# A change to a kernel

A Trainium2 kernel in raw Bass. Each change is traced through the code before it is run; then its result is given, and at the end why.

## The inputs

From the reference program:

~~~python
kernel_name = 'mk_hybrid_d1_jaxref_r4_9c7f5c'
~~~

The reference program's inputs, by name, type and shape:

~~~text
L0_attn_a_x: float32 [2, 1024, 512]
L0_attn_a_Wq: float32 [512, 512]
L0_attn_a_bq: float32 [512]
L0_attn_a_Wk: float32 [512, 512]
L0_attn_a_bk: float32 [512]
L0_attn_a_Wv: float32 [512, 512]
L0_attn_a_bv: float32 [512]
L0_attn_a_Wbeta: float32 [512, 4]
L0_attn_a_bbeta: float32 [4]
L0_attn_a_Walpha: float32 [512, 4]
L0_attn_a_balpha: float32 [4]
L0_attn_b_W_q: float32 [512, 512]
L0_attn_b_W_k: float32 [512, 512]
L0_attn_b_W_v: float32 [512, 512]
L0_attn_b_W_o: float32 [512, 512]
L0_ffn_wq_gate: int32 [1408, 512]
L0_ffn_s_gate: float32 [1408]
L0_ffn_wq_up: int32 [1408, 512]
L0_ffn_s_up: float32 [1408]
L0_ffn_wq_down: int32 [512, 1408]
L0_ffn_s_down: float32 [512]
~~~

## The kernel

This version passes the check below. Parts that the changes do not touch are left out, as marked.

~~~python
from contextlib import ExitStack
import concourse.bass as bass
from concourse import mybir
F32 = mybir.dt.float32
F32R = mybir.dt.float32r
BF16 = mybir.dt.bfloat16
I32 = mybir.dt.int32
ALU = mybir.AluOpType
ACT = mybir.ActivationFunctionType
AX = mybir.AxisListType
P = 128
BATCHES = 2
TOKENS = 2048
D = 512
KT = D // P
HEADS = D // P
HID = 1408
JT = HID // P
GT = 4
GROUP = GT * P
BT = 2 * GT
BTOK = BT * P
ZERO_POINT = 128.0
# ... lines 24 to 27 left out
RING = 2
BODIES = [("start", 1, {2: 4}),
# ... lines 30 to 36 stand in the diff
def fills_before(phase, bank):
# ... lines 38 to 46 left out
def hybrid_layer_kernel(nc, x, wq, wk, wv, w_ab, bq, bk, bv, b_ab,
                        wqT, wkT, wvT, wo, gateT, s_gate, upT, s_up, downT, s_down, out):
    base = (nc.sbuf_base + 63) // 64 * 64
    def at(name, offset, cols, dtype=F32):
        return nc.alloc_sbuf_tensor_at(name, [P, cols], dtype, offset=base + offset)
    xres = at("xres", 0, 16 * D)
    codes_gu = at("codes_gu", 32768, 8 * HID, I32)
    w_gu = at("w_gu", 32768, 8 * HID, F32R)
    xt_hi = at("xt_hi", 77824, KT * BTOK, F32R)
    xt_lo = at("xt_lo", 94208, KT * BTOK, F32R)
    R1, W2, CONST = 110592, 143360, 204800
# ... lines 58 to 61 left out
    sg_col = at("sg_col", CONST + 6656, JT)
    su_col = at("su_col", CONST + 6720, JT)
# ... lines 64 to 72 left out
    wqk_hi = at("wqk_hi", R1, 2 * KT * D, F32R)
    wqk_raw = at("wqk_raw", R1 + 16384, 2 * KT * D)
    wqk_lo = at("wqk_lo", R1 + 16384, 2 * KT * D, F32R)
    wv_hi = at("wv_hi", W2, KT * D, F32R)
    wv_raw = at("wv_raw", W2 + 8192, KT * D)
    wv_lo = at("wv_lo", W2 + 8192, KT * D, F32R)
# ... lines 79 to 116 left out
    mask_b = at("mask_b", W2 + 56064, D, BF16)
# ... lines 118 to 142 stand in the diff
    pT_hi = at("pT_hi", W2 + 53248, BTOK, F32R)
    pT_lo = at("pT_lo", W2 + 57344, BTOK, F32R)
    psum = nc.alloc_psum_tensor("psum", [P, 8 * 512], F32)
    def bank(i, n=1):
        return psum[:, i * 512:(i + n) * 512]
    def sem(name):
# ... lines 149 to 155 stand in the diff
    wk_in = sem("wk_in")
# ... lines 157 to 166 stand in the diff
    consts_done = sem("consts_done")
    wa_hi = sem("wa_hi")
    wa_lo = sem("wa_lo")
# ... lines 170 to 184 left out
    gu_ready = sem("gu_ready")
    wd_ready = {"F1": sem("wd1_ready"), "F2": sem("wd2_ready")}
    hid_hi_ready = sem("hid_hi_ready")
    hid_split = sem("hid_split")
    down_done = sem("down_done")
    x_updated = sem("x_updated")
    qk_split = sem("qk_split")
    vo_hi_done = sem("vo_hi_done")
    vo_split = sem("vo_split")
    hi_done = sem("hi_done")
    pT_hi_done = sem("pT_hi_done")
# ... lines 196 to 198 left out
    def a_job(s, i):
        n = 13 * s + i
        return n % 2, n // 2
    def k_job(s, c):
        return a_job(s, 1 if c == 0 else 5 + 2 * c)
    def v_job(s, c):
# ... lines 205 to 211 stand in the diff
        if phase == "start":
            return xres[:, l * D:(l + 1) * D]
# ... lines 214 to 221 left out
        return b * 8 + (LN_BASE[phase] + l)
# ... lines 223 to 228 stand in the diff
            self.eng, self.phase, self.b = eng, phase, b
        def value(self, use):
            return turn(self.phase, use[0], self.b, use[1])
        def free(self, use):
            self.eng.wait_ge(drained[use[0]], self.value(use))
        def full(self, use):
            self.eng.wait_ge(filled[use[0]], self.value(use))
        def read_out(self, use):
            self.eng.wait_ge(drained[use[0]], self.value(use) + 1)
    block = nc.Block()
    def cols(t, i, n=D):
        return t[:, i * n:(i + 1) * n]
    with block as blk:
        @blk.sync
        def _(sp):
            for i in range(8):
                sp.sem_inc(drained[i], 1)
            for s in (hid_split, x_updated):
                sp.sem_inc(s, RING)
            xv = x.rearrange("(g t p) d -> g p t d", p=P, t=GT)
            xs = [xres[:, g * GT * D:(g + 1) * GT * D].rearrange("p (t d) -> p t d", d=D) for g in range(4)]
# ... lines 250 to 256 stand in the diff
            weights(wqk_raw[:, KT * D:2 * KT * D], wk, wk_in)
            sp.dma_start(bk_rows[:, :], bk.partition_broadcast(P)).then_inc(rows_in, 16)
            sp.dma_start(bv_rows[:, :], bv.partition_broadcast(P)).then_inc(rows_in, 16)
            sp.dma_start(ab_bias[:, :], b_ab.partition_broadcast(P)).then_inc(rows_in, 16)
            sp.dma_start(bq_col[:, :], bq).then_inc(rows_in, 16)
            weights(wv_raw[:, :], wv, wv_in)
# ... lines 263 to 294 stand in the diff
                pool.wait_ge(ln_var_done, n + 1)
                nc.gpsimd.tensor_tensor(ln_rstd[:, slot:slot + 1], ln_var[:, slot:slot + 1],
                                        minus_half[:, 0:1], ALU.pow).then_inc(ln_rstd_done, 1)
            nc.gpsimd.memset(wab_raw[:, :], 0.0).then_inc(wab_zero, 1)
# ... lines 299 to 319 left out
            with pool.Fori(0, BATCHES) as b:
# ... lines 321 to 356 left out
                for s in range(2):
# ... lines 358 to 360 left out
                    for c in range(4):
# ... lines 362 to 369 left out
                        elif s == 0:
# ... lines 371 to 381 stand in the diff
                        u = Use(pool, phase, b)
                        u.read_out((4 + t, s))
                        xs = xres[:, bass.ds(b * (BT * D) + (4 * s + t) * D, D)]
                        nc.gpsimd.tensor_tensor(xs, xs, cols(yt, t % 2), ALU.add).then_inc(x_updated, 1)
                    for J in range(2 * JT):
# ... lines 387 to 394 stand in the diff
                            rstd(ln_n(phase, b, l), l % 4)
# ... lines 396 to 401 stand in the diff
                            alone(pool)
# ... lines 403 to 409 stand in the diff
                        add_y(1, t)
            ffn("F1")
            with pool.Fori(0, BATCHES) as b:
# ... lines 413 to 416 left out
        def _(act):
            def split_hi(phase, b, l):
                use = prep_use(phase, l)
                Use(act, phase, b).full(use)
                nc.scalar.activation(xt_tile(xt_hi, prep_col(phase, l)),
                                     bank(use[0]).rearrange("p (k n) -> p k n", k=KT),
                                     ACT.Copy).then_inc(xt_hi_done, 1)
            nc.scalar.preload_act_table_set("natural_log_exp_and_others")
            act.wait_ge(wab_in, 16)
# ... lines 426 to 438 stand in the diff
                    use = a_job(s, 0)
                    u.full(use)
                    nc.scalar.activation(ab_row[0:8, :], bank(use[0])[0:8, :], ACT.Copy).then_inc(drained[use[0]], 1)
# ... lines 442 to 492 left out
                for s in range(2):
                    for c in range(4):
# ... lines 495 to 504 left out
                        if c < 2:
                            split_hi("A", b, 4 * s + 2 * c + 1)
                        if c == 3 and s == 0:
# ... lines 508 to 513 stand in the diff
                        s, j = J // JT, J % JT
                        u.full((0, J))
                        act.wait_ge(drained[1], u.value((1, J)) - 1)
# ... lines 517 to 538 stand in the diff
                u = Use(act, "B", b)
                def high(dst, job):
                    u.full((job % 2, job // 2))
                    nc.scalar.activation(dst, bank(job % 2), ACT.Copy).then_inc(hi_done, 1)
                def softmax(i):
                    u.full((4, i))
                    act.wait_ge(nmax_done, b * 8 + (i + 1))
                    nc.scalar.activation(probs[:, :], bank(4, 2), ACT.Exp, scale=SCALE,
                                         bias=nmax[:, i % 2:i % 2 + 1],
# ... lines 548 to 573 stand in the diff
            def stats(phase, b, l):
# ... lines 575 to 582 left out
            def normalise(phase, b, l):
                n, r = ln_n(phase, b, l), l % 4
                dve.wait_ge(ln_rstd_done, n + 1)
                nc.vector.tensor_scalar(cols(xn, l % 2), prep_x(phase, b, l), ln_mv[:, 2 * r:2 * r + 1],
                                        ln_rstd[:, r:r + 1], ALU.subtract, ALU.mult).then_inc(ln_xn_done, 1)
            def split_lo(phase, b, l):
                use = prep_use(phase, l)
                dve.wait_ge(xt_hi_done, ln_n(phase, b, l) + 1)
                nc.vector.tensor_tensor(xt_tile(xt_lo, prep_col(phase, l)),
                                        bank(use[0]).rearrange("p (k n) -> p k n", k=KT),
                                        xt_tile(xt_hi, prep_col(phase, l)).bitcast(F32),
# ... lines 594 to 599 stand in the diff
                split_lo(phase, b, l0)
                normalise(phase, b, l0 + 2)
                split_lo(phase, b, l0 + 1)
# ... lines 603 to 619 stand in the diff
                u = Use(dve, "A", b)
# ... lines 621 to 689 left out
                def y_out(s, c):
# ... lines 691 to 702 left out
                    nc.vector.tensor_tensor(xs, xs, bank(7), ALU.add).then_inc(drained[7], 1)
                nc.vector.memset(state[:, :], 0.0).then_inc(state_zero, 1)
                k_out(0, 0)
# ... lines 706 to 711 stand in the diff
                for s in range(2):
                    for c in range(4):
# ... lines 714 to 732 left out
                        if c == 0:
# ... lines 734 to 736 left out
                            stats("A", b, l + 2)
# ... lines 738 to 746 stand in the diff
                            alone(dve)
# ... lines 748 to 762 stand in the diff
                    u = Use(dve, phase, b)
                    def residual(s):
# ... lines 765 to 770 stand in the diff
                    for J in range(2 * JT):
# ... lines 772 to 775 left out
                        dve.wait_ge(hid_split, n + 1)
# ... lines 777 to 789 stand in the diff
                            normalise(phase, b, 4 * s + j // 2 - 1)
# ... lines 791 to 800 stand in the diff
                                        ALU.subtract).then_inc(drained[i % 2], 1)
            dve.wait_ge(x_updated, 16 + RING)
            with dve.Fori(0, BATCHES) as b:
# ... lines 804 to 806 left out
                def low(dst, hi, job, k):
                    dve.wait_ge(hi_done, b * 16 + (8 + k + 1))
                    nc.vector.tensor_tensor(dst, bank(job % 2), hi.bitcast(F32),
                                            ALU.subtract).then_inc(drained[job % 2], 1)
                def row_max(i):
                    r = slice(i % 2, i % 2 + 1)
                    u.full((4, i))
                    nc.vector.reduce_max(smax[:, r], bank(4, 2), AX.X).then_inc(smax_done, 1)
                    dve.wait_ge(smax_done, b * 8 + (i + 1))
# ... lines 816 to 853 stand in the diff
        def _(pe):
            def mm(out, lhsT, rhs, start, stop):
                return nc.tensor.matmul(out, lhsT, rhs, start=start, stop=stop)
            def product(out, left, right, ks=KT):
                for k in range(ks):
                    (lh, ll), (rh, rl) = left(k), right(k)
                    mm(out, lh, rh, k == 0, False)
                    mm(out, lh, rl, False, False)
                    last = mm(out, ll, rh, False, k == ks - 1)
                return last
            def pair(hi, lo, a, n):
                return hi[:, a:a + n], lo[:, a:a + n]
            def turn_tile(phase, b, l):
                use = prep_use(phase, l)
                pe.wait_ge(ln_xn_done, ln_n(phase, b, l) + 1)
                Use(pe, phase, b).free(use)
                for k in range(KT):
                    last = nc.tensor.transpose(bank(use[0])[:, k * P:(k + 1) * P],
                                               xn[:, (l % 2) * D + k * P:(l % 2) * D + (k + 1) * P], ident[:, :])
                last.then_inc(filled[use[0]], 1)
            def xt(k, col, n):
                return pair(xt_hi, xt_lo, k * BTOK + col, n)
# ... lines 876 to 879 left out
            with pe.Fori(0, BATCHES) as b:
# ... lines 881 to 888 left out
                def logits_turned(s):
# ... lines 890 to 892 left out
                    for c in range(4):
                        last = nc.tensor.transpose(bank(3)[:, 8 * c:8 * c + 8], ab_row[0:8, c * P:(c + 1) * P],
                                                   ident[0:8, 0:8])
# ... lines 896 to 914 stand in the diff
                def log_sums(s):
# ... lines 916 to 918 left out
                    mm(bank(3)[:, 16:32], ones[:, :], g_la[:, :], True, True).then_inc(filled[3], 1)
# ... lines 920 to 976 left out
                for s in range(2):
                    for c in range(4):
# ... lines 979 to 997 left out
# ... lines 998 to 1005 stand in the diff
                    u.free((3, 0))
                    def up(J, out, w0):
                        s, j = J // JT, J % JT
                        u.free((out, J))
                        for k in range(KT):
# ... lines 1011 to 1013 left out
                            last = mm(bank(out), w, xl, False, k == KT - 1)
                        last.then_inc(filled[out], 1)
# ... lines 1016 to 1027 stand in the diff
                        if j < JT - 1:
                            last.then_inc(down_done, 1)
                    for J in range(2 * JT):
                        s, j = J // JT, J % JT
                        if J == JT:
                            u.free((2, 2))
# ... lines 1034 to 1043 stand in the diff
            for bnk in (2, 3):
# ... lines 1045 to 1047 left out
            for i in range(4):
                um.free((i % 2, i // 2))
                product(bank(i % 2), lambda k: pair(qk_hi, qk_lo, k * D + i * P, P),
                        lambda k: pair(qk_hi, qk_lo, (KT + k) * D, D)).then_inc(filled[i % 2], 1)
# ... lines 1052 to 1077 stand in the diff
                        last = product(bank(4 + half), lambda k: pair(aT_hi, aT_lo, k * GROUP + (i % 4) * P, P),
                                       lambda k: xt(k, half * GROUP, GROUP))
                    last.then_inc(filled[4], 1)
                def turn_probs(i):
                    u.read_out((4, i))
                    u.free((2, i))
                    for t in range(BT):
# ... lines 1085 to 1123 stand in the diff
    import concourse.bacc as bacc
# ... lines 1125 to 1150 left out
~~~

## The check

Each version is built for the chip and then run in the instruction-level simulator with its race detector on. The run must end, and the outputs must be finite and agree with the reference within bounds. A version can fail by a data race, a semaphore race, a deadlock, NaN or inf, wrong values, a read of memory that it has not written, or a refusal by the build. The simulator fills memory that was never written with NaN and refuses most reads of bytes that still belong to an earlier tile.

## Change 1, to the kernel above

~~~diff
--- before.py
+++ after.py
@@ -30,7 +30,7 @@
           ("A", 2, {0: 13, 1: 13, 2: 8, 3: 12, 4: 8, 5: 16, 6: 8, 7: 8}),
           ("F1", 2, {0: 22, 1: 22, 2: 4, 3: 4, 4: 2, 5: 2, 6: 2, 7: 2}),
           ("mid", 1, {0: 4, 1: 4}),
-          ("B", 2, {0: 12, 1: 12, 2: 8, 4: 8, 6: 4, 7: 4}),
+          ("B", 2, {0: 10, 1: 10, 2: 8, 4: 8, 6: 6, 7: 6}),
           ("F2", 2, {0: 22, 1: 22, 2: 4, 3: 4, 4: 2, 5: 2, 6: 2, 7: 2})]
 LN_BASE = {"start": 0, "A": 4, "F1": 20, "B": 36, "F2": 52}
 FFN_BASE = {"F1": 0, "F2": 1}
@@ -118,25 +118,28 @@
     wab_hi = at("wab_hi", W2 + 57088, KT * P, F32R)
     wab_raw = at("wab_raw", W2 + 59136, KT * P)
     wab_lo = at("wab_lo", W2 + 59136, KT * P, F32R)
-    codes_d = {"F1": at("codes_d1", R1, JT * D, I32), "F2": at("codes_d2", W2, JT * D, I32)}
-    w_d = {"F1": at("w_d1", R1, JT * D, F32R), "F2": at("w_d2", W2, JT * D, F32R)}
+    codes_d = {"F1": at("codes_d1", R1, JT * D, I32), "F2": at("codes_d2", W2 + 16384, JT * D, I32)}
+    w_d = {"F1": at("w_d1", R1, JT * D, F32R), "F2": at("w_d2", W2 + 16384, JT * D, F32R)}
     silu = at("silu", W2 + 40960, 2 * GROUP)
     hid = at("hid", W2 + 45056, 2 * GROUP)
-    hid_hi = at("hid_hi", W2 + 49152, 2 * GROUP, F32R)
-    hid_lo = at("hid_lo", W2 + 53248, 2 * GROUP, F32R)
+    hid_hi = {"F1": at("hid_hi1", W2 + 32768, 4 * GROUP, F32R), "F2": at("hid_hi2", W2, 4 * GROUP, F32R)}
+    hid_lo = at("hid_lo", W2 + 49152, 4 * GROUP, F32R)
     yt = at("yt", W2 + 57344, 2 * D)
     qk_hi = at("qk_hi", W2, 2 * KT * D, F32R)
     qk_raw = at("qk_raw", W2 + 16384, 2 * KT * D)
     qk_lo = at("qk_lo", W2 + 16384, 2 * KT * D, F32R)
-    vo_hi = at("vo_hi", R1, 2 * KT * D, F32R)
-    vo_raw = at("vo_raw", R1 + 16384, 2 * KT * D)
-    vo_lo = at("vo_lo", R1 + 16384, 2 * KT * D, F32R)
+    wvT_raw = at("wvT_raw", R1, KT * D)
+    wvT_lo = at("wvT_lo", R1, KT * D, F32R)
+    wvT_hi = at("wvT_hi", R1 + 8192, KT * D, F32R)
+    wo_hi = at("wo_hi", R1 + 16384, KT * D, F32R)
+    wo_raw = at("wo_raw", R1 + 24576, KT * D)
+    wo_lo = at("wo_lo", R1 + 24576, KT * D, F32R)
     g_hi = at("g_hi", W2 + 32768, KT * D, F32R)
     g_lo = at("g_lo", W2 + 40960, KT * D, F32R)
-    wvo_hi = at("wvo_hi", W2, KT * D, F32R)
-    wvo_lo = at("wvo_lo", W2 + 8192, KT * D, F32R)
-    aT_hi = at("aT_hi", W2 + 16384, KT * GROUP, F32R)
-    aT_lo = at("aT_lo", W2 + 24576, KT * GROUP, F32R)
+    aT_hi = at("aT_hi", W2, KT * GROUP, F32R)
+    aT_lo = at("aT_lo", W2 + 8192, KT * GROUP, F32R)
+    wvo_hi = at("wvo_hi", W2 + 16384, KT * D, F32R)
+    wvo_lo = at("wvo_lo", W2 + 24576, KT * D, F32R)
     v_hi = at("v_hi", R1, BT * D, F32R)
     v_lo = at("v_lo", R1 + 16384, BT * D, F32R)
     probs = at("probs", W2 + 49152, BTOK)
@@ -149,7 +152,7 @@
         return nc.alloc_semaphore(name)
     filled = [sem(f"psum_filled{i}") for i in range(8)]
     drained = [sem(f"psum_drained{i}") for i in range(8)]
-    x_in = sem("x_in")
+    x_in = [sem(f"x_in{t}") for t in range(GT)]
     x_rest_in = sem("x_rest_in")
     wab_zero = sem("wab_zero")
     wab_in = sem("wab_in")
@@ -157,10 +160,13 @@
     wv_in = sem("wv_in")
     wq_in = sem("wq_in")
     rows_in = sem("rows_in")
+    cols_in = sem("cols_in")
     gu_in = sem("gu_in")
     qk_in = sem("qk_in")
-    vo_in = sem("vo_in")
+    wvT_in = sem("wvT_in")
+    wo_in = sem("wo_in")
     d_in = {"F1": sem("d1_in"), "F2": sem("d2_in")}
+    d1_mid_in = sem("d1_mid_in")
     sd_in = sem("sd_in")
     x_out = sem("x_out")
     consts_set = sem("consts_set")
@@ -205,7 +211,7 @@
         return a_job(s, 2 if c == 0 else 6 + 2 * c)
     PREP = {"start": lambda l: (2, l), "A": lambda l: (2, l), "F1": lambda l: (2 + l % 2, l // 2),
             "F2": lambda l: (2 + l % 2, l // 2),
-            "B": lambda l: ((l if l < 4 else 16 + l) % 2, (l if l < 4 else 16 + l) // 2)}
+            "B": lambda l: (6 + l % 2, l // 2) if l < 4 else (l % 2, 6 + l // 2)}
     def prep_use(phase, l):
         return PREP[phase](l)
     def prep_x(phase, b, l):
@@ -223,6 +229,8 @@
     waits_alone = sem("waits_alone")
     def alone(eng):
         eng.sem_inc(waits_alone, 1)
+    def pT(i):
+        return (aT_hi[:, 0:BTOK], aT_lo[:, 0:BTOK]) if i == BT - 1 else (pT_hi[:, :], pT_lo[:, :])
     other_batch = [None]
     class Use:
         def __init__(self, eng, phase, b):
@@ -250,7 +258,8 @@
             def weights(dst, src, s):
                 sp.dma_start(dst.rearrange("p (k n) -> p k n", k=src.shape[0] // P),
                              src.rearrange("(k p) n -> p k n", p=P)).then_inc(s, 16)
-            sp.dma_start(xs[0], xv[0]).then_inc(x_in, 16)
+            for t in range(GT):
+                sp.dma_start(xres[:, t * D:(t + 1) * D], x[t * P:(t + 1) * P, :]).then_inc(x_in[t], 16)
             sp.wait_ge(wab_zero, 1)
             wab = wab_raw[:, :].rearrange("p (k n) -> p k n", k=KT)
             sp.dma_start(wab[:, :, 0:2 * HEADS], w_ab.rearrange("(k p) n -> p k n", p=P)).then_inc(wab_in, 16)
@@ -263,32 +272,32 @@
             weights(wqk_raw[:, 0:KT * D], wq, wq_in)
             for g in range(1, 4):
                 sp.dma_start(xs[g], xv[g]).then_inc(x_rest_in, 16)
-            sp.dma_start(sg_col[:, :], s_gate).then_inc(rows_in, 16)
-            sp.dma_start(su_col[:, :], s_up).then_inc(rows_in, 16)
+            sp.dma_start(sg_col[:, :], s_gate).then_inc(cols_in, 16)
+            sp.dma_start(su_col[:, :], s_up).then_inc(cols_in, 16)
             weights(codes_gu[:, 0:4 * HID], gateT, gu_in)
             weights(codes_gu[:, 4 * HID:8 * HID], upT, gu_in)
             use = Use(sp, "A", 1)
-            for bnk in (0, 1):
-                use.full((bnk, 12))
-            weights(codes_d["F1"][:, :], downT, d_in["F1"])
+            for h in (2, 3):
+                use.full(a_job(1, 3 + h))
+            weights(codes_d["F1"][:, 0:4 * D], downT[0:4 * P, :], d_in["F1"])
+            weights(codes_d["F1"][:, 8 * D:JT * D], downT[8 * P:JT * P, :], d_in["F1"])
+            use.full(k_job(1, 3))
+            weights(codes_d["F1"][:, 4 * D:8 * D], downT[4 * P:8 * P, :], d1_mid_in)
+            weights(wo_raw[:, :], wo, wo_in)
             use.read_out((7, 7))
             sp.dma_start(sd_rows[:, :], s_down.partition_broadcast(P)).then_inc(sd_in, 16)
             weights(qk_raw[:, 0:KT * D], wqT, qk_in)
             weights(qk_raw[:, KT * D:2 * KT * D], wkT, qk_in)
-            use = Use(sp, "F1", 1)
-            use.full((7, 1))
-            weights(vo_raw[:, 0:KT * D], wvT, vo_in)
-            weights(vo_raw[:, KT * D:2 * KT * D], wo, vo_in)
+            sp.wait_ge(down_done, 20 + 10 + KT)
+            weights(wvT_raw[:, :], wvT, wvT_in)
             use = Use(sp, "B", 1)
-            use.full((0, 9))
-            use.full((1, 9))
-            use.full((4, 7))
+            use.full((0, 7))
+            use.full((1, 7))
             weights(codes_d["F2"][:, :], downT, d_in["F2"])
-            ov = out.rearrange("(g t p) d -> g p t d", p=P, t=GT)
-            for g in range(4):
-                sp.wait_ge(x_updated, RING + 16 + 4 * (g + 1))
-                sp.dma_start(ov[g], xs[g]).then_inc(x_out, 16)
-            sp.wait_ge(x_out, 4 * 16)
+            for t in range(4 * GT):
+                sp.wait_ge(x_updated, RING + 16 + t + 1)
+                sp.dma_start(out[t * P:(t + 1) * P, :], xres[:, t * D:(t + 1) * D]).then_inc(x_out, 16)
+            sp.wait_ge(x_out, 4 * GT * 16)
         @blk.gpsimd
         def _(pool):
             def rstd(n, slot):
@@ -371,11 +380,10 @@
                             scale_k(1, 0)
                             log_steps(1, 0)
             def ffn(phase):
-                nd = 5 if phase == "F1" else 5
-                pool.wait_ge(d_in[phase], 16)
-                nc.gpsimd.tensor_scalar(w_d[phase][:, (JT - nd) * D:], codes_d[phase][:, (JT - nd) * D:],
-                                        -ZERO_POINT, None, ALU.add).then_inc(wd_ready[phase], 1)
-                pool.wait_ge(qk_in, 32)
+                pool.wait_ge(d_in[phase], 32 if phase == "F1" else 16)
+                for j in range(8 if phase == "F1" else 0, JT):
+                    nc.gpsimd.tensor_scalar(cols(w_d[phase], j), cols(codes_d[phase], j),
+                                            -ZERO_POINT, None, ALU.add).then_inc(wd_ready[phase], 1)
                 with pool.Fori(0, BATCHES) as b:
                     def add_y(s, t):
                         n = b * 8 + (16 * FFN_BASE[phase] + 4 * s + t)
@@ -387,8 +395,8 @@
                         s, j = J // JT, J % JT
                         n = b * 22 + (44 * FFN_BASE[phase] + J)
                         pool.wait_ge(hid_hi_ready, n + 1)
-                        nc.gpsimd.tensor_tensor(cols(hid_lo, J % 2), cols(hid, J % 2),
-                                                cols(hid_hi, J % 2).bitcast(F32),
+                        nc.gpsimd.tensor_tensor(cols(hid_lo, J % 4), cols(hid, J % 2),
+                                                cols(hid_hi[phase], J % 4).bitcast(F32),
                                                 ALU.subtract).then_inc(hid_split, 1)
                         if j in (1, 3, 5, 7):
                             l = 4 * s + j // 2
@@ -396,6 +404,8 @@
                         if phase == "F1" and j in (8, 10):
                             i = 2 * s + (j - 8) // 2
                             m = b * 4 + i
+                            if i == 0:
+                                pool.wait_ge(qk_in, 32)
                             piece = bass.ds(b * (KT * D) + i * D, D)
                             nc.gpsimd.tensor_copy(qk_hi[:, piece], qk_raw[:, piece]).then_inc(qk_split, 1)
                             pool.wait_ge(qk_split, m * 2 + 1)
@@ -403,7 +413,7 @@
                             nc.gpsimd.tensor_tensor(qk_lo[:, piece], qk_raw[:, piece],
                                                     qk_hi[:, piece].bitcast(F32),
                                                     ALU.subtract).then_inc(qk_split, 1)
-                        if J == JT:
+                        if J == JT + 1:
                             for t in range(4):
                                 add_y(0, t)
                     for t in range(4):
@@ -426,13 +436,12 @@
             nc.scalar.activation(wab_hi[:, :], wab_raw[:, :], ACT.Copy).then_inc(wa_hi, 1)
             for l in range(4):
                 split_hi("start", 0, l)
-            act.wait_ge(wk_in, 16)
-            nc.scalar.activation(wqk_hi[:, KT * D:], wqk_raw[:, KT * D:], ACT.Copy).then_inc(wa_hi, 1)
-            act.wait_ge(wv_in, 16)
-            nc.scalar.activation(wv_hi[:, :], wv_raw[:, :], ACT.Copy).then_inc(wa_hi, 1)
-            act.wait_ge(wq_in, 16)
-            nc.scalar.activation(wqk_hi[:, 0:KT * D], wqk_raw[:, 0:KT * D], ACT.Copy).then_inc(wa_hi, 1)
-            act.wait_ge(rows_in, 6 * 16)
+            for w_in, hi, raw, w0 in ((wk_in, wqk_hi, wqk_raw, KT), (wv_in, wv_hi, wv_raw, 0),
+                                      (wq_in, wqk_hi, wqk_raw, 0)):
+                act.wait_ge(w_in, 16)
+                for k in range(KT):
+                    nc.scalar.activation(cols(hi, w0 + k), cols(raw, w0 + k), ACT.Copy).then_inc(wa_hi, 1)
+            act.wait_ge(rows_in, 4 * 16)
             with act.Fori(0, BATCHES) as b:
                 u = Use(act, "A", b)
                 def logits_row(s):
@@ -508,6 +517,7 @@
                             head(1)
             def ffn(phase):
                 nc.scalar.preload_act_table(ACT.Silu)
+                act.wait_ge(cols_in, 32)
                 with act.Fori(0, BATCHES) as b:
                     u = Use(act, phase, b)
                     for J in range(2 * JT):
@@ -517,22 +527,25 @@
                         nc.scalar.activation(cols(silu, J % 2), bank(0), ACT.Silu,
                                              scale=sg_col[:, j:j + 1]).then_inc(drained[0], 1)
                         u.read_out((1, J))
-                        if J >= 2 and (J - 2) % JT < JT - 1:
-                            act.wait_ge(down_done, b * 20 + (40 * FFN_BASE[phase] + (J - 2) // JT * 10
-                                                             + (J - 2) % JT + 1))
-                        elif J >= 2:
-                            u.full((7, (J - 2) // JT))
-                        nc.scalar.activation(cols(hid_hi, J % 2), cols(hid, J % 2),
+                        if J >= 4 and (J - 4) % JT < JT - 1:
+                            act.wait_ge(down_done, b * 20 + (40 * FFN_BASE[phase] + (J - 4) // JT * 10
+                                                             + (J - 4) % JT + 1))
+                        elif J >= 4:
+                            u.full((7, (J - 4) // JT))
+                        nc.scalar.activation(cols(hid_hi[phase], J % 4), cols(hid, J % 2),
                                              ACT.Copy).then_inc(hid_hi_ready, 1)
                         if j in (3, 5, 7, 9):
                             split_hi(phase, b, 4 * s + (j - 3) // 2)
             ffn("F1")
             nc.scalar.preload_act_table(ACT.Exp)
-            act.wait_ge(vo_in, 32)
-            for i in range(8):
-                nc.scalar.activation(cols(vo_hi, i), cols(vo_raw, i), ACT.Copy).then_inc(vo_hi_done, 1)
+            act.wait_ge(wo_in, 16)
+            act.wait_ge(wvT_in, 16)
+            Use(act, "F1", 1).full((7, 1))
             um = Use(act, "mid", 0)
             for i in range(8):
+                if i < 4:
+                    nc.scalar.activation(cols(wvT_hi, i), cols(wvT_raw, i), ACT.Copy).then_inc(vo_hi_done, 1)
+                    nc.scalar.activation(cols(wo_hi, i), cols(wo_raw, i), ACT.Copy).then_inc(vo_hi_done, 1)
                 um.full((i % 2, i // 2))
                 nc.scalar.activation(cols(g_hi if i < 4 else wvo_hi, i % 4), bank(i % 2), ACT.Copy).then_inc(hi_done, 1)
             with act.Fori(0, BATCHES) as b:
@@ -548,26 +561,34 @@
                                          accum_out=rowsum[:, i % 2:i % 2 + 1]).then_inc(drained[4], 1)
                 def pT_high(i):
                     u.full((2, i))
-                    nc.scalar.activation(pT_hi[:, :], bank(2, 2), ACT.Copy).then_inc(pT_hi_done, 1)
-                for l in range(4):
-                    split_hi("B", b, l)
+                    nc.scalar.activation(pT(i)[0], bank(2, 2), ACT.Copy).then_inc(pT_hi_done, 1)
+                high(cols(v_hi, 0), 0)
+                high(cols(v_hi, 1), 1)
+                split_hi("B", b, 0)
+                split_hi("B", b, 1)
+                high(cols(v_hi, 2), 2)
+                high(cols(v_hi, 3), 3)
+                split_hi("B", b, 2)
+                split_hi("B", b, 3)
                 for i in range(4):
-                    high(cols(v_hi, i), 4 + i)
-                for i in range(4):
-                    high(cols(aT_hi, i), 8 + i)
+                    high(cols(aT_hi, i), 4 + i)
+                high(cols(v_hi, 4), 8)
+                high(cols(v_hi, 5), 9)
                 softmax(0)
-                for i in range(4):
-                    high(cols(v_hi, 4 + i), 12 + i)
+                high(cols(v_hi, 6), 10)
+                high(cols(v_hi, 7), 11)
                 pT_high(0)
                 for i in range(1, 8):
-                    if i == 4:
+                    softmax(i)
+                    if i == 3:
                         for m in range(4):
-                            high(cols(aT_hi, m), 16 + m)
-                    softmax(i)
+                            high(cols(aT_hi, m), 12 + m)
                     if i == 7:
-                        for l in range(4, 8):
-                            split_hi("B", b, l)
+                        split_hi("B", b, 4)
+                        split_hi("B", b, 5)
                     pT_high(i)
+                split_hi("B", b, 6)
+                split_hi("B", b, 7)
             ffn("F2")
         @blk.vector
         def _(dve):
@@ -594,6 +615,7 @@
                                         ALU.subtract).then_inc(drained[use[0]], 1)
             def prep_four(phase, b, l0):
                 for l in range(l0, l0 + 4):
+                    dve.wait_ge(x_in[l], 16)
                     stats(phase, b, l)
                 normalise(phase, b, l0)
                 normalise(phase, b, l0 + 1)
@@ -603,17 +625,17 @@
                 normalise(phase, b, l0 + 3)
                 split_lo(phase, b, l0 + 2)
                 split_lo(phase, b, l0 + 3)
-            dve.wait_ge(x_in, 16)
             prep_four("start", 0, 0)
-            for i, (lo, raw, hi) in enumerate(((wab_lo[:, :], wab_raw[:, :], wab_hi[:, :]),
-                                               (wqk_lo[:, KT * D:], wqk_raw[:, KT * D:], wqk_hi[:, KT * D:]),
-                                               (wv_lo[:, :], wv_raw[:, :], wv_hi[:, :]),
-                                               (wqk_lo[:, 0:KT * D], wqk_raw[:, 0:KT * D], wqk_hi[:, 0:KT * D]))):
-                dve.wait_ge(wa_hi, i + 1)
-                nc.vector.tensor_tensor(lo, raw, hi.bitcast(F32), ALU.subtract).then_inc(wa_lo, 1)
-            dve.wait_ge(rows_in, 6 * 16)
-            dve.wait_ge(x_rest_in, 48)
-            dve.wait_ge(gu_in, 32)
+            dve.wait_ge(wa_hi, 1)
+            nc.vector.tensor_tensor(wab_lo[:, :], wab_raw[:, :], wab_hi[:, :].bitcast(F32),
+                                    ALU.subtract).then_inc(wa_lo, 1)
+            for i, (lo, raw, hi, w0) in enumerate(((wqk_lo, wqk_raw, wqk_hi, KT), (wv_lo, wv_raw, wv_hi, 0),
+                                                   (wqk_lo, wqk_raw, wqk_hi, 0))):
+                for k in range(KT):
+                    dve.wait_ge(wa_hi, KT * i + k + 2)
+                    nc.vector.tensor_tensor(cols(lo, w0 + k), cols(raw, w0 + k), cols(hi, w0 + k).bitcast(F32),
+                                            ALU.subtract).then_inc(wa_lo, 1)
+            dve.wait_ge(rows_in, 4 * 16)
             with dve.Fori(0, BATCHES) as b:
                 row0 = dve.snap(b * (BT * D))
                 other_batch[0] = dve.snap(BT * D - row0)
@@ -706,6 +728,7 @@
                 gate_a(0)
                 v_out(0, 0)
                 gate_b(0)
+                dve.wait_ge(x_rest_in, 48)
                 stats("A", b, 0)
                 stats("A", b, 1)
                 gate_c(0)
@@ -738,9 +761,12 @@
                             stats("A", b, l + 3)
                         state_out(s, c)
                         y_out(s, c)
-                        piece = bass.ds(b * (4 * HID) + (4 * s + c) * (HID // 2), HID // 2)
-                        nc.vector.tensor_scalar(w_gu[:, piece], codes_gu[:, piece], -ZERO_POINT, None,
-                                                ALU.add).then_inc(gu_ready, 1)
+                        if s == 1:
+                            if c == 0:
+                                dve.wait_ge(gu_in, 32)
+                            piece = bass.ds(b * (4 * HID) + c * HID, HID)
+                            nc.vector.tensor_scalar(w_gu[:, piece], codes_gu[:, piece], -ZERO_POINT, None,
+                                                    ALU.add).then_inc(gu_ready, 1)
                         if c == 3 and s == 0:
                             gate_c(1)
                             u.read_out((7, 3))
@@ -748,15 +774,18 @@
                             stats("A", b, 4)
                             stats("A", b, 5)
             def ffn(phase):
-                nd = 6
-                dve.wait_ge(d_in[phase], 16)
-                nc.vector.tensor_scalar(w_d[phase][:, 0:nd * D], codes_d[phase][:, 0:nd * D], -ZERO_POINT, None,
-                                        ALU.add).then_inc(wd_ready[phase], 1)
-                dve.wait_ge(sd_in, 16)
                 if phase == "F1":
+                    dve.wait_ge(d_in[phase], 32)
+                    nc.vector.tensor_scalar(w_d[phase][:, 0:4 * D], codes_d[phase][:, 0:4 * D], -ZERO_POINT, None,
+                                            ALU.add).then_inc(wd_ready[phase], 1)
+                    dve.wait_ge(d1_mid_in, 16)
+                    nc.vector.tensor_scalar(w_d[phase][:, 4 * D:8 * D], codes_d[phase][:, 4 * D:8 * D], -ZERO_POINT,
+                                            None, ALU.add).then_inc(wd_ready[phase], 1)
                     Use(dve, "A", 1).read_out((7, 7))
                 else:
-                    Use(dve, "B", 1).read_out((7, 3))
+                    Use(dve, "B", 1).read_out((7, 5))
+                    Use(dve, "B", 1).read_out((6, 5))
+                dve.wait_ge(cols_in, 32)
                 with dve.Fori(0, BATCHES) as b:
                     row0 = dve.snap(b * (BT * D))
                     other_batch[0] = dve.snap(BT * D - row0)
@@ -765,6 +794,8 @@
                         for t in range(4):
                             n = b * 8 + (16 * FFN_BASE[phase] + 4 * s + t)
                             u.full((4 + t, s))
+                            if t == 0 and s == 0:
+                                dve.wait_ge(sd_in, 16)
                             dve.wait_ge(x_updated, n + 1)
                             nc.vector.tensor_tensor(cols(yt, t % 2), bank(4 + t), sd_rows[:, :],
                                                     ALU.mult).then_inc(drained[4 + t], 1)
@@ -777,13 +808,13 @@
                         nc.vector.scalar_tensor_tensor(out=cols(hid, J % 2), in0=bank(1), scalar=su_col[:, j:j + 1],
                                                        in1=cols(silu, J % 2), op0=ALU.mult,
                                                        op1=ALU.mult).then_inc(drained[1], 1)
-                        if J == JT:
+                        if J == JT + 1:
                             residual(0)
                         if j in (3, 5, 7, 9):
                             split_lo(phase, b, 4 * s + (j - 3) // 2)
                         if j in (1, 3, 5, 7):
                             if j == 1 and s == 1:
-                                dve.wait_ge(x_updated, b * 8 + (16 * FFN_BASE[phase] + 4 + RING))
+                                dve.wait_ge(x_updated, b * 8 + (16 * FFN_BASE[phase] + RING))
                                 alone(dve)
                             stats(phase, b, 4 * s + j // 2)
                         if j in (2, 4, 6, 8):
@@ -791,10 +822,13 @@
                     residual(1)
             ffn("F1")
             for i in range(8):
-                dve.wait_ge(vo_hi_done, i + 1)
-                nc.vector.tensor_tensor(cols(vo_lo, i), cols(vo_raw, i), cols(vo_hi, i).bitcast(F32),
-                                        ALU.subtract).then_inc(vo_split, 1)
-            for i in range(8):
+                if i < 4:
+                    dve.wait_ge(vo_hi_done, 2 * i + 1)
+                    nc.vector.tensor_tensor(cols(wvT_lo, i), cols(wvT_raw, i), cols(wvT_hi, i).bitcast(F32),
+                                            ALU.subtract).then_inc(vo_split, 1)
+                    dve.wait_ge(vo_hi_done, 2 * i + 2)
+                    nc.vector.tensor_tensor(cols(wo_lo, i), cols(wo_raw, i), cols(wo_hi, i).bitcast(F32),
+                                            ALU.subtract).then_inc(vo_split, 1)
                 dve.wait_ge(hi_done, i + 1)
                 nc.vector.tensor_tensor(cols(g_lo if i < 4 else wvo_lo, i % 4), bank(i % 2),
                                         cols(g_hi if i < 4 else wvo_hi, i % 4).bitcast(F32),
@@ -816,38 +850,67 @@
                     nc.vector.tensor_scalar(nmax[:, r], smax[:, r], -SCALE, None, ALU.mult).then_inc(nmax_done, 1)
                 def pT_low(i):
                     dve.wait_ge(pT_hi_done, b * 8 + (i + 1))
-                    nc.vector.tensor_tensor(pT_lo[:, :], bank(2, 2), pT_hi[:, :].bitcast(F32),
+                    nc.vector.tensor_tensor(pT(i)[1], bank(2, 2), pT(i)[0].bitcast(F32),
                                             ALU.subtract).then_inc(drained[2], 1)
                 def out_add(i):
                     r = slice(i % 2, i % 2 + 1)
                     u.read_out((4, i))
                     nc.vector.reciprocal(rden[:, r], rowsum[:, r]).then_inc(rden_done, 1)
                     dve.wait_ge(rden_done, b * 8 + (i + 1))
-                    u.full((6 + i % 2, i // 2))
+                    u.full((6 + i % 2, 2 + i // 2))
                     xs = xres[:, bass.ds(row0 + i * D, D)]
                     nc.vector.scalar_tensor_tensor(out=xs, in0=bank(6 + i % 2), scalar=rden[:, r], in1=xs,
                                                    op0=ALU.mult, op1=ALU.add).then_inc(drained[6 + i % 2], 1)
-                prep_four("B", b, 0)
+                stats("B", b, 0)
+                stats("B", b, 1)
+                normalise("B", b, 0)
+                normalise("B", b, 1)
+                low(cols(v_lo, 0), cols(v_hi, 0), 0, 0)
+                stats("B", b, 2)
+                stats("B", b, 3)
+                low(cols(v_lo, 1), cols(v_hi, 1), 1, 1)
+                split_lo("B", b, 0)
+                normalise("B", b, 2)
+                split_lo("B", b, 1)
+                normalise("B", b, 3)
+                low(cols(v_lo, 2), cols(v_hi, 2), 2, 2)
+                low(cols(v_lo, 3), cols(v_hi, 3), 3, 3)
+                split_lo("B", b, 2)
+                split_lo("B", b, 3)
                 for i in range(4):
-                    low(cols(v_lo, i), cols(v_hi, i), 4 + i, i)
-                for i in range(4):
-                    low(cols(aT_lo, i), cols(aT_hi, i), 8 + i, 4 + i)
+                    low(cols(aT_lo, i), cols(aT_hi, i), 4 + i, 4 + i)
+                low(cols(v_lo, 4), cols(v_hi, 4), 8, 8)
+                low(cols(v_lo, 5), cols(v_hi, 5), 9, 9)
                 row_max(0)
-                for i in range(4):
-                    low(cols(v_lo, 4 + i), cols(v_hi, 4 + i), 12 + i, 8 + i)
+                low(cols(v_lo, 6), cols(v_hi, 6), 10, 10)
+                low(cols(v_lo, 7), cols(v_hi, 7), 11, 11)
                 pT_low(0)
-                for i in range(1, 8):
-                    if i == 4:
+                for i in range(1, 7):
+                    row_max(i)
+                    if i == 3:
                         for m in range(4):
-                            low(cols(aT_lo, m), cols(aT_hi, m), 16 + m, 12 + m)
-                    row_max(i)
+                            low(cols(aT_lo, m), cols(aT_hi, m), 12 + m, 12 + m)
                     out_add(i - 1)
-                    if i == 7:
-                        u.read_out((7, 2))
-                        u.read_out((6, 3))
-                        alone(dve)
-                        prep_four("B", b, 4)
                     pT_low(i)
+                    if i in (4, 5):
+                        if i == 4:
+                            u.free((6, 0))
+                            u.free((7, 0))
+                            alone(dve)
+                        stats("B", b, 2 * i - 4)
+                        stats("B", b, 2 * i - 3)
+                    if i == 6:
+                        normalise("B", b, 4)
+                        normalise("B", b, 5)
+                row_max(7)
+                split_lo("B", b, 4)
+                normalise("B", b, 6)
+                split_lo("B", b, 5)
+                normalise("B", b, 7)
+                pT_low(7)
+                out_add(6)
+                split_lo("B", b, 6)
+                split_lo("B", b, 7)
                 out_add(7)
             ffn("F2")
         @blk.tensor
@@ -896,19 +959,19 @@
                     last.then_inc(filled[3], 1)
                 def k_rows(s, c):
                     use = k_job(s, c)
-                    pe.wait_ge(wa_lo, 2)
+                    pe.wait_ge(wa_lo, 1 + KT)
                     u.free(use)
                     product(bank(use[0]), lambda k: xt(k, s * GROUP + c * P, P),
                             lambda k: pair(wqk_hi, wqk_lo, (KT + k) * D, D)).then_inc(filled[use[0]], 1)
                 def v_rows(s, c):
                     use = v_job(s, c)
-                    pe.wait_ge(wa_lo, 3)
+                    pe.wait_ge(wa_lo, 1 + 2 * KT)
                     u.free(use)
                     product(bank(use[0]), lambda k: xt(k, s * GROUP + c * P, P),
                             lambda k: pair(wv_hi, wv_lo, k * D, D)).then_inc(filled[use[0]], 1)
                 def q_cols(s, h):
                     use = a_job(s, 3 + h)
-                    pe.wait_ge(wa_lo, 4)
+                    pe.wait_ge(wa_lo, 1 + 3 * KT)
                     u.free(use)
                     product(bank(use[0]), lambda k: pair(wqk_hi, wqk_lo, k * D + h * P, P),
                             lambda k: xt(k, s * GROUP, GROUP)).then_inc(filled[use[0]], 1)
@@ -998,8 +1061,7 @@
                         if c == 3 and s == 0:
                             head(1)
             def ffn(phase):
-                pe.wait_ge(gu_ready, 16)
-                pe.wait_ge(wd_ready[phase], 2)
+                pe.wait_ge(gu_ready, 8)
                 with pe.Fori(0, BATCHES) as b:
                     u = Use(pe, phase, b)
                     u.free((2, 0))
@@ -1016,12 +1078,14 @@
                     def down(J):
                         s, j = J // JT, J % JT
                         n = b * 22 + (44 * FFN_BASE[phase] + J)
+                        if J == 0:
+                            pe.wait_ge(wd_ready[phase], 5 if phase == "F1" else JT)
                         pe.wait_ge(hid_split, n + (RING + 1))
                         for t in range(4):
                             if j == 0:
                                 u.free((4 + t, s))
-                            o = (J % 2) * GROUP + t * P
-                            mm(bank(4 + t), hid_hi[:, o:o + P], cols(w_d[phase], j), j == 0, False)
+                            o = (J % 4) * GROUP + t * P
+                            mm(bank(4 + t), hid_hi[phase][:, o:o + P], cols(w_d[phase], j), j == 0, False)
                             last = mm(bank(4 + t), hid_lo[:, o:o + P], cols(w_d[phase], j), False, j == JT - 1)
                             if j == JT - 1:
                                 last.then_inc(filled[4 + t], 1)
@@ -1034,10 +1098,11 @@
                             u.free((3, 2))
                         up(J, 0, 0)
                         up(J, 1, KT)
-                        if J > 0:
-                            down(J - 1)
+                        if J > 1:
+                            down(J - 2)
                         if j in (3, 5, 7, 9):
                             turn_tile(phase, b, 4 * s + (j - 3) // 2)
+                    down(2 * JT - 2)
                     down(2 * JT - 1)
             Use(pe, "A", 1).read_out((2, 7))
             ffn("F1")
@@ -1052,26 +1117,30 @@
             pe.wait_ge(vo_split, 8)
             for i in range(4, 8):
                 um.free((i % 2, i // 2))
-                product(bank(i % 2), lambda k: pair(vo_hi, vo_lo, k * D + (i - 4) * P, P),
-                        lambda k: pair(vo_hi, vo_lo, (KT + k) * D, D)).then_inc(filled[i % 2], 1)
-            um.read_out((0, 3))
-            um.read_out((1, 3))
+                product(bank(i % 2), lambda k: pair(wvT_hi, wvT_lo, k * D + (i - 4) * P, P),
+                        lambda k: pair(wo_hi, wo_lo, k * D, D)).then_inc(filled[i % 2], 1)
             with pe.Fori(0, BATCHES) as b:
                 u = Use(pe, "B", b)
                 def values(i):
-                    job = (4 + i) if i < 4 else (8 + i)
+                    job = i if i < 4 else 4 + i
                     u.free((job % 2, job // 2))
-                    product(bank(job % 2), lambda k: xt(k, i * P, P),
-                            lambda k: pair(wvo_hi, wvo_lo, k * D, D)).then_inc(filled[job % 2], 1)
+                    for k in range(KT):
+                        if i == 0 and k > 1:
+                            um.read_out((k % 2, 3))
+                        xh, xl = xt(k, i * P, P)
+                        mm(bank(job % 2), xh, cols(wvo_hi, k), k == 0, False)
+                        mm(bank(job % 2), xh, cols(wvo_lo, k), False, False)
+                        last = mm(bank(job % 2), xl, cols(wvo_hi, k), False, k == KT - 1)
+                    last.then_inc(filled[job % 2], 1)
                 def queries(s):
                     for m in range(4):
-                        job = (8 if s == 0 else 16) + m
+                        job = (4 if s == 0 else 12) + m
                         u.free((job % 2, job // 2))
                         product(bank(job % 2), lambda k: pair(g_hi, g_lo, k * D + m * P, P),
                                 lambda k: xt(k, s * GROUP, GROUP)).then_inc(filled[job % 2], 1)
                 def scores(i):
                     if i % 4 == 0:
-                        for job in ((10, 11) if i == 0 else (18, 19)):
+                        for job in ((6, 7) if i == 0 else (14, 15)):
                             u.read_out((job % 2, job // 2))
                     u.free((4, i))
                     for half in range(2):
@@ -1085,39 +1154,58 @@
                         last = nc.tensor.transpose(bank(2, 2)[:, t * P:(t + 1) * P], probs[:, t * P:(t + 1) * P],
                                                    ident[:, :])
                     last.then_inc(filled[2], 1)
-                def attend(i):
+                def attend(i, t0=0, t1=BT):
                     if i == 0:
-                        for job in (14, 15):
+                        for job in (10, 11):
                             u.read_out((job % 2, job // 2))
-                    u.read_out((2, i))
-                    u.free((6 + i % 2, i // 2))
-                    product(bank(6 + i % 2), lambda t: pair(pT_hi, pT_lo, t * P, P),
-                            lambda t: pair(v_hi, v_lo, t * D, D), BT).then_inc(filled[6 + i % 2], 1)
+                    use = (6 + i % 2, 2 + i // 2)
+                    if t0 == 0:
+                        u.read_out((2, i))
+                        u.free(use)
+                    ph, pl = pT(i)
+                    for t in range(t0, t1):
+                        left, vh, vl = slice(t * P, (t + 1) * P), cols(v_hi, t), cols(v_lo, t)
+                        mm(bank(use[0]), ph[:, left], vh, t == 0, False)
+                        mm(bank(use[0]), ph[:, left], vl, False, False)
+                        last = mm(bank(use[0]), pl[:, left], vh, False, t == BT - 1)
+                    if t1 == BT:
+                        last.then_inc(filled[use[0]], 1)
                 u.free((0, 0))
                 u.free((1, 0))
-                for l in range(4):
-                    turn_tile("B", b, l)
-                for i in range(4):
-                    values(i)
-                u.read_out((0, 1))
-                u.read_out((1, 1))
+                values(0)
+                values(1)
+                turn_tile("B", b, 0)
+                turn_tile("B", b, 1)
+                values(2)
+                values(3)
+                turn_tile("B", b, 2)
+                turn_tile("B", b, 3)
                 queries(0)
+                u.read_out((6, 1))
+                u.read_out((7, 1))
+                values(4)
+                values(5)
                 scores(0)
-                for i in range(4, 8):
-                    values(i)
+                values(6)
+                values(7)
                 turn_probs(0)
-                for i in range(1, 8):
-                    if i == 4:
+                for i in range(1, 7):
+                    scores(i)
+                    if i == 3:
                         queries(1)
-                    scores(i)
                     attend(i - 1)
-                    if i == 7:
-                        for l in range(4, 8):
-                            turn_tile("B", b, l)
                     turn_probs(i)
+                scores(7)
+                turn_tile("B", b, 4)
+                turn_tile("B", b, 5)
+                attend(6, 0, 4)
+                turn_probs(7)
+                attend(6, 4, 8)
+                turn_tile("B", b, 6)
+                turn_tile("B", b, 7)
                 attend(7)
             for bnk in (0, 1):
-                Use(pe, "B", 1).read_out((bnk, 11))
+                Use(pe, "B", 1).read_out((bnk, 9))
             ffn("F2")
 def kernel(**inputs):
     import numpy as np
~~~

### Trace

1. Hunks in order.
- `BODIES`: B banks 0 and 1 go from 12 to 10 fills, banks 6 and 7 from 4 to 6.
- Buffers: `codes_d`/`w_d` F2 move to W2+16384; `hid_hi` is split per phase and, like `hid_lo`, gets 4 slots; `vo_*` is split into `wvT_*` and `wo_*`; `aT` and `wvo` swap places.
- Semaphores: `x_in` becomes a list; `cols_in`, `wvT_in`, `wo_in` and `d1_mid_in` are new.
- `PREP["B"]` and `pT(i)` change.
- SP: x, `downT`, `wo`, `wvT` and `out` move in pieces with new waits.
- Pool ffn: per-j conversion, `J % 4`, a later `qk_in` wait, `add_y(0, t)` at `J == JT + 1`.
- ACT: weights split per k, the down wait goes to J-4, mid and B are reordered.
- DVE: per-k low parts, moved waits, `gu` pieces of HID, `residual(0)` at `J == JT + 1`, a smaller `x_updated` wait, B reordered.
- PE: new `wa_lo` counts, `gu_ready` 8, `wd_ready` 5 or 11, `down(J - 2)`, B reordered.

2. B fill counts. Jobs are values 0-3, queries 4-7, values 8-11, queries 12-15, so banks 0 and 1 take 8 each. Preps l=4..7 take (0,8), (1,8), (0,9), (1,9), which gives 10. Banks 6 and 7 take two preps each, then `2 + i // 2` = 2..5, which gives 6. The table agrees.

3. Start counts. `rows_in` now gets bk, bv, ab and bq, which is 64, and the shown waits ask for `4 * 16`. `cols_in` gets 32. `wa_hi` reaches 13; DVE waits `KT * i + k + 2` = 2..13. PE asks 5, 9 and 13 of `wa_lo`, in the order k, v, q. `gu_ready` gets 4 pieces of HID in each of two batches, 8 in all, covering 8*HID columns. All of these agree.

4. Are the early `downT` loads safe? Bytes R1+0..8192 are wq_hi and R1+16384..22528 are in wq_lo. The waits on `a_job(1, 5)` = (0,9) and `a_job(1, 6)` = (1,9) follow the last q products. The middle piece and `wo_raw` (R1+24576) lie on wk_hi and wk_lo, and follow `k_job(1, 3)` = (0,12). Completion of a later matmul covers earlier ones, since the Trainium skill says matmuls complete in program order. `wd_ready` for F1 is 3 from Pool and 2 from DVE, 5; for F2 it is 11.

5. wvT and mid. The wait of 34 on `down_done` is 20 + 10 + 4: batch 1, s=1, j=0..3 are done, exactly the 8192 bytes of `wvT_raw`. The hi parts are written after `full((7, 1))`, past the last down. `vo_hi_done` 2i+1 and 2i+2 match the alternating ACT copies. `wvo` lies on qk_lo, written after products 0-3. That closes.

6. FFN rings. ACT at J>=4 waits for down(J-4) before slot J%4; Pool's `hid_lo` follows `hid_hi_ready`. PE issues down(J-4) after up(J-2), so that wait is met.

7. Does moving `residual(0)` and `add_y(0, t)` to `J == JT + 1` keep the two engines in step? JT is 11, so J is 12, s is 1 and j is 1. Formerly J=11 had j=0, where neither engine has layer-norm work. Now j=1 falls in `if j in (1, 3, 5, 7)` on both.

Pool at J=12 runs in program order:
- the subtraction into `hid_lo`, incrementing `hid_split`;
- `rstd(ln_n(phase, b, l), l % 4)` with l = 4*1 + 0 = 4, whose first line is `pool.wait_ge(ln_var_done, n + 1)`;
- only afterwards `if J == JT + 1:` with `add_y(0, t)`, which increments `x_updated`.

DVE at J=12 runs:
- the hid product;
- `if J == JT + 1: residual(0)`;
- split_lo, which j=1 does not select;
- `stats(phase, b, 4 * s + j // 2)`, which is stats for l=4.

8. Values of F1, b=0. SP gave `x_updated` RING = 2. In residual(0), n = 4*0 + t, and DVE waits `x_updated` >= n+1. For t=0 it needs 1 and passes; for t=1 it needs 2 and passes. For t=2 it needs 3, so one `add_y` must have run. No earlier increment exists: the adds are Pool's, at J=12 and after the loop, and this is the first FFN.

Pool needs `ln_var_done` to reach ln_n("F1", 0, 4)+1 = 20+4+1 = 25. The body of `stats` is left out, but rstd's `n + 1` count goes with one increment per tile. By then DVE has run stats l=0..3 of F1 (J=1,3,5,7), giving 24. The 25th is the stats call behind residual(0).

9. Can either side get round the other? Pool's add_y stands behind rstd in its stream, and DVE's stats stands behind residual; each engine executes its own stream in order, and a wait holds what follows it. The `x_updated` wait before stats, now only RING in b=0, is no help, because it comes after residual. DVE stops at t=2 and Pool at rstd l=4. Before that, DVE's t=0 and t=1 need `full((4, 0))` and `full((5, 0))` from down(10), issued by PE at J=12 after up(12); it needs `hid_split` for J=10, which Pool has given. So the stop is reached on every schedule. PE then stalls at down(11), whose `u.free` on a later bank needs residual's drains, and ACT stalls behind it.

10. The remaining places, briefly. In B, scores read all of xt, and the split into tiles 0-3 comes after softmax(7), so after scores(7). pT(7) lies on aT, whose last reader is scores(7); turn_probs(7) comes later on PE. F2 codes cover W2+16384..38912 (wvo and part of g_hi) after jobs 14 and 15, the last queries. Rowsum slots alternate, and out_add(i-1) precedes row_max(i+1). In the tail, split_lo 4 and 5 precede normalise 6 and 7, so xn slots are safe. No fault is seen in B, but it is never reached.

11. Weighing. One fault is certain: at J=12 of F1, batch 0, DVE's `dve.wait_ge(x_updated, n + 1)` in residual(0), t=2, waits for Pool's add_y, while Pool's rstd waits for DVE's stats behind that residual. The other moved waits and buffers close. The forecast is a hang in the first FFN.

Verdict before the run: it deadlocks (chance of passing: 4 in 100).

### Result

The version deadlocked.

~~~text
DeadlockException: Deadlock detected!
simulate(): machine quiescent with 15 timeline(s) still parked — deadlock:
  Core 0: DVE waits for PL, PL waits for DVE.
  The program has branches, so an instruction said to be still to come may never run.
  Core 0: DVE is stuck at I-3075 (TensorTensor, kernel.py:800): x_updated (Sem162) is 2 and must be >= 3. PL I-619 (TensorTensor, kernel.py:393) would add 1, but comes 3 instructions after I-613, where PL is stuck; 15 more instructions would add to it.
  Core 0: PL is stuck at I-613 (TensorTensor, kernel.py:305): ln_var_done (Sem143) is 24 and must be >= 25. DVE I-2907 (TensorScalarPtr, kernel.py:602) adds 1 on each pass of its loop, and DVE is stuck in that loop at I-3075; 23 more instructions would add to it.
  Core 0: ACT is stuck at I-1548 (RegisterAlu, just before kernel.py:
~~~

## Trying a fix

Step 8 found this cycle: at J = 12, DVE's `TensorTensor` needs `x_updated` 3 and has 2, while Pool needs `ln_var_done` 25 and has 24. Pool's `if J == JT + 1:` set it off by putting `add_y(0, t)` behind `rstd`. A repair must put the adds first. The message is cut at ACT.

~~~diff
--- before.py
+++ after.py
@@ -399,4 +399,7 @@
                                                 cols(hid_hi[phase], J % 4).bitcast(F32),
                                                 ALU.subtract).then_inc(hid_split, 1)
+                        if J == JT + 1:
+                            for t in range(4):
+                                add_y(0, t)
                         if j in (1, 3, 5, 7):
                             l = 4 * s + j // 2
@@ -414,7 +417,4 @@
                                                     qk_hi[:, piece].bitcast(F32),
                                                     ALU.subtract).then_inc(qk_split, 1)
-                        if J == JT + 1:
-                            for t in range(4):
-                                add_y(0, t)
                     for t in range(4):
                         add_y(1, t)
~~~

Pool's `add_y(0, 0)` now needs only the drain that residual(0) gives at t = 0, so `x_updated` reaches 3 and DVE goes on to its stats, which then release `rstd`. PE's down(10) needs `hid_split` for J = 10 only, so it closes no new cycle. Counts and buffers stay as they were, and both FFN phases share the mended line. The main risk is a second fault in mid or B, which the hang kept from running. Chance of passing: 84 in 100.

The patched version passed the check.

The run confirms that the J = 12 cycle is gone and that no second fault in mid or B fails the check; the patched version was not run on a chip. The patch cures the fault and keeps `J == JT + 1`, but Pool's `rstd` for l=4 now follows four adds. "A repair must put the adds first" is false: DVE's `residual(0)` behind its `stats` would also break the cycle.

## Why change 1 failed

A wait holds every later instruction of its own engine's stream, so two engines that wait for each other must not each have the signal that the other waits for behind their own wait, unless credits given beforehand cover enough of the waits. The rule comes from the code and the message. Before the change both calls ran at J=11, where j=0 selects no layer-norm work on either engine. With no other increment able to come, a chip would hang as well.

The trace in hindsight. The trace's forecast was right. Steps 7 to 9 decided it.

Inexact, step 9: ACT does not stall behind PE. PE issues up(13) before down(11), so ACT gets its input for J=13 and then stops at `u.read_out((1, J))`, which needs DVE's hid product of J=13.

Step 8 took one `ln_var_done` increment per tile from left-out lines in `stats`; the message's count agrees with it. Step 3 likewise rested on partly hidden weight and row code. The failing run never reached region B; the patched version keeps that order and passes in the simulator.

To carry over. When a cross-engine exchange is moved to another loop trip, list what else that trip runs on both engines, and check that the two streams do not each put the signal that the other waits for behind their own wait, counting the initial credits (here RING = 2).
